# A change to a kernel

A Trainium2 kernel in raw Bass. Each change is traced through the code before it is run; then its result is given, and at the end why.

## The inputs

From the reference program:

~~~python
kernel_name = 'mk_early_fusion_d1_tok_img1024_r4_d7e3c1'
~~~

The reference program's inputs, by name, type and shape:

~~~text
x: float32 [32, 3, 96, 96]
txt: float32 [32, 77, 256]
L0_tok_W_lin: float32 [256, 768]
L0_tok_b_lin: float32 [256]
L0_tok_class_token: float32 [1, 1, 256]
L0_tok_position_embeddings: float32 [1, 37, 256]
L0_attn_Wq: float32 [256, 256]
L0_attn_Wk: float32 [256, 256]
L0_attn_Wv: float32 [256, 256]
L0_attn_Wo: float32 [256, 256]
L0_ffn_gate_w: float32 [8, 256]
L0_ffn_expert_w: float32 [8, 256, 256]
~~~

## The kernel

This version passes the check below. Parts that the changes do not touch are left out, as marked.

~~~python
from contextlib import ExitStack
import concourse.bass as bass
from concourse import mybir
F32 = mybir.dt.float32
F32R = mybir.dt.float32r
F16 = mybir.dt.float16
BF16 = mybir.dt.bfloat16
U32 = mybir.dt.uint32
ALU = mybir.AluOpType
ACT = mybir.ActivationFunctionType
AX_X = mybir.AxisListType.X
P = 128
D = 256
KD = D // P
B = 32
S = 114
WIN = 64
NPATCH = 36
FEAT = 768
KF = FEAT // P
HEADS = 16
DH = D // HEADS
NE = 8
GB = 4
PAIRS = B // 2
NG = B // GB
NREST = B * (S - WIN)
RT = NREST // P
RLAST = NREST - RT * P
CH = NE * D // 512
TXT_WIN = WIN - NPATCH - 1
EPS = 1e-5
def fusion_kernel(nc, xT, wlinT, embT, txt_win, rest, rest_last, wqkvo, gateT, expT, consts,
                  out_win, out_rest, out_rest_last):
    ctx = ExitStack()
    with ctx:
# ... lines 37 to 43 left out
        ident = const[:, 0:P]
        head_mask = const[:, P:P + 4]
        iota_e = const[:, P + 4:P + 4 + NE]
        eps_col = sb("eps_col", [P, 4])
        wlin = sb("wlin", [P, KF, D])
# ... lines 49 to 54 left out
        g_split = sb("g_split", [P, KD, NE, 2], F32R)
        e_raw = sb("e_raw", [P, KD, NE * D])
        e_hi = sb("e_hi", [P, KD, NE * D], F32R)
        e_lo = sb("e_lo", [P, KD, NE * D], F32R)
        win = sb("win", [P, PAIRS * D])
        rst = sb("rst", [P, (RT + 1) * D])
# ... lines 61 to 78 left out
        norm_2 = sb("norm_2", [P, 3, D])
        x2_hi = sb("x2_hi", [P, 3, KD, P], F32R)
        x2_lo = sb("x2_lo", [P, 3, KD, P], F32R)
        logit = sb("logit", [P, 3, NE])
        top8 = sb("top8", [P, 3, 8])
        topi = sb("topi", [P, 3, 8], U32)
        topf = sb("topf", [P, 3, 2])
        wexp = sb("wexp", [P, 3, 4])
        wsel = sb("wsel", [P, 3, 2, NE])
        wfull = sb("wfull", [P, 3, NE])
        ST1, STW = RT + 1, RT + 3
        NST = RT + 5
        bn = sb("bn", [P, NST, 6])
        mv = sb("mv", [P, NST, 2])
        ve = sb("ve", [P, NST])
        rstd = sb("rstd", [P, NST])
        negm = sb("negm", [P, NST])
        shift = sb("shift", [P, NST])
        SP_ = bank("score_bank", [P, 2, 512])
        O_ = bank("value_bank", [P, 8, 2, 2, DH])
        T_ = bank("norm_t_bank", [P, KD, P])
# ... lines 100 to 106 stand in the diff
            bn1 mv1 rstd1_ve rstd1_pow rstd1 norm1_ready x1T_done x1_hi_done x1_lo_done
            q_done q_taken k_done k_taken v_done v1_taken vr_ready v2_ready v3_ready
            score_done max_done exp_done inv_done
            pT_done pT_hi_done pT_lo_done pv_done attn_ready cT_done cT_hi_done cT_lo_done
            wo_done res_done bnw mvw rstdw_ve rstdw_pow rstdw
            rest_pad bnr mvr rstdr_ve rstdr_pow rstdr
            norm2_ready x2T_done x2_hi_done x2_lo_done
            logit_done top_val logit_taken index_done ex_done gi_done gd_done g0_done g1_done gm_done gs_done
            weights_ready chunk_done chunk_part chunk_used"""
        m = {n: sem(n) for n in names.split()}
        def wait(eng, name, value):
            if not (isinstance(value, int) and value <= 0):
                eng.wait_ge(m[name], value)
        def wait_apart(eng, name, value):
            if not isinstance(value, int):
                eng.wait_ge(m["consts_ready"], 1)
# ... lines 123 to 137 stand in the diff
            return is_at(s, 0)
        def attends(s):
            return not is_at(s, NG)
        def prepares(s):
            return not (is_at(s, NG) or is_at(s, NG - 1))
        def supersteps(eng, body):
            body(0)
            with eng.Fori(1, NG - 1) as s:
                body(s)
            body(NG - 1)
            body(NG)
        block = ctx.enter_context(nc.Block())
# ... lines 150 to 158 stand in the diff
                    sp.dma_start(win[WIN * b + NPATCH + 1:WIN * (b + 1), cols],
                                 txt_win[b, :, cols]).then_inc(m[name], 16)
# ... lines 161 to 168 stand in the diff
                sp.dma_start(xg[:], xT[s + 2] if isinstance(s, int) else
                             xT[bass.ds(s + 2, 1)].squeeze(0)).then_inc(m["d_x"], 16)
            def store_rest(x, r):
                wait(sp, "chunk_used", CH * (x + 1))
                sp.dma_start(out_rest[:, bass.ds(r * D, D)], rst_at(r)).then_inc(m["d_out"], 16)
            def store_win(x, t):
                wait(sp, "chunk_used", CH * (x + 1))
                sp.dma_start(out_win[:, bass.ds(t * D, D)], win_at(t)).then_inc(m["d_out"], 16)
            wait(sp, "emb_done", 1)
            sp.dma_start(xg[:], xT[1]).then_inc(m["d_x"], 16)
# ... lines 179 to 199 stand in the diff
            pool.memset(win[:], 0.0).then_inc(m["zeroed"], 1)
            pool.memset(hT[:], 0.0).then_inc(m["zeroed"], 1)
            pool.memset(eps_col[:, 0:1], EPS)
            pool.memset(eps_col[:, 1:2], -0.5)
            pool.memset(eps_col[:, 3:4], -1.0)
            pool.memset(eps_col[:, 2:3], 1.0).then_inc(m["consts_ready"], 1)
            pool.wait_ge(m["consts_ready"], 1)
            def inverse_deviation(kind, n, c):
                wait(pool, {"rstd1": "mv1", "rstdw": "mvw"}[kind], n + 1)
                pool.tensor_tensor(ve[:, c:c + 1], mv[:, c, 1:2], eps_col[:, 0:1],
                                   ALU.add).then_inc(m[kind + "_ve"], 1)
                wait(pool, kind + "_ve", n + 1)
                pool.tensor_tensor(rstd[:, c:c + 1], ve[:, c:c + 1], eps_col[:, 1:2],
                                   ALU.pow).then_inc(m[kind + "_pow"], 1)
                wait_apart(pool, kind + "_pow", n + 1)
                pool.tensor_scalar(shift[:, c:c + 1], mv[:, c, 0:1], -1.0,
                                   rstd[:, c:c + 1], ALU.mult, ALU.mult).then_inc(m[kind], 1)
            def inverse_deviation_rest(n, r0, r1):
                r = slice(r0, r1)
                def column(c):
                    return eps_col[:, c:c + 1].to_broadcast([P, r1 - r0])
                pool.wait_ge(m["mvr"], r1)
                pool.tensor_tensor(ve[:, r], mv[:, r, 1], column(0), ALU.add).then_inc(m["rstdr_ve"], 1)
                pool.tensor_tensor(negm[:, r], mv[:, r, 0], column(3), ALU.mult).then_inc(m["rstdr_ve"], 1)
                pool.wait_ge(m["rstdr_ve"], 2 * (n + 1))
# ... lines 225 to 247 stand in the diff
                wait(pool, "v2_ready", 2 * (g + 1))
                wait(pool, "vr_ready", 2 * (g + 1))
                for b in range(2):
                    h = slice(WIN * b, WIN * (b + 1))
                    pool.tensor_tensor(v_bd[2][h, :, b], v_rest[h], v_bd[1][h, :, b],
# ... lines 253 to 270 stand in the diff
                    inverse_deviation("rstd1", 2 * (s + 1), ST1)
# ... lines 272 to 277 stand in the diff
                    inverse_deviation("rstdw", 2 * s + 1, STW + 1)
# ... lines 279 to 314 stand in the diff
                for c in range(8):
                    i = act.activation(prob[:, c, b], SP_[:, b, WIN * c:WIN * (c + 1)], ACT.Exp,
                                       bias=neg_max[:, b, c:c + 1], accum_out=ssum[:, c, b:b + 1])
                if b == 1:
                    i.then_inc(m["exp_done"], 1)
            def prob_hi(t):
                wait(act, "pT_done", t + 1)
                copy(pT_hi[:].rearrange("p c q -> p (c q)"),
                     SP_[:].rearrange("p b n -> p (b n)")).then_inc(m["pT_hi_done"], 1)
            def context_hi(t):
                wait(act, "cT_done", t + 1)
                copy(cT_hi[:].rearrange("p h b q -> p b h q"),
                     U_[:, 0:D].rearrange("p (b h q) -> p b h q", b=2, h=2)).then_inc(m["cT_hi_done"], 1)
            def norm1_hi(g, j):
                wait(act, "x1T_done", 2 * g + j + 1)
                copy(x1_hi[:, :, P * j:P * (j + 1)], T_[:]).then_inc(m["x1_hi_done"], 1)
            def take_q(g):
                wait(act, "q_done", g + 1)
                if first(g):
                    act.wait_ge(m["patch_const"], 1)
                src = PR[:].rearrange("p (n q) -> p n q", q=WIN)
                for hs in range(2):
                    h = slice(WIN * hs, WIN * (hs + 1))
                    copy(q_bd[h].rearrange("p c b h q -> p (c b) h q")[:, :, hs], src[h],
                         scale=DH ** -0.5).then_inc(m["q_taken"], 1)
            def take_k(g):
                wait(act, "k_done", g + 1)
                src = PR[:].rearrange("p (n q) -> p n q", q=WIN)
                for hh in range(4):
                    copy(k_bd[:].rearrange("p c b h k -> p (c b) h k")[:, :, hh], src,
                         scale=head_mask[:, hh:hh + 1]).then_inc(m["k_taken"], 1)
            def take_v(g):
                wait(act, "v_done", g + 1)
                src = PR[:].rearrange("p (n d) -> p n d", d=32)
                for b in range(2):
                    h = slice(WIN * b, WIN * (b + 1))
                    copy(v_bd[0][h, :, b], src[h]).then_inc(m["v1_taken"], 1)
            def second_v_part(g):
                wait(act, "vr_ready", 2 * (g + 1))
# ... lines 354 to 365 stand in the diff
            act.wait_ge(m["d_gate"], 16)
            copy(g_split[:, :, :, 0], g_raw[:]).then_inc(m["gate_hi"], 1)
            norm1(0, 0)
# ... lines 369 to 381 stand in the diff
                norm2_hi(tile_no(s, 1), 1)
                if attends(s):
                    softmax_exp(2 * s, 0)
                    softmax_exp(2 * s, 1)
                gate_exp(tile_no(s, 1), 1)
                if attends(s):
# ... lines 388 to 399 stand in the diff
                    softmax_exp(2 * s + 1, 0)
                    context_hi(2 * s)
                norm2_hi(tile_no(s, 2), 2)
                if attends(s):
# ... lines 404 to 413 stand in the diff
                if attends(s):
                    norm2_win(1, 2 * s)
                if prepares(s):
                    take_v(s + 1)
                gate_exp(tile_no(s + 1, 0), 0)
                if attends(s):
                    context_hi(2 * s + 1)
# ... lines 421 to 452 stand in the diff
                    wait(dve, "chunk_used", CH * x + c)
# ... lines 454 to 461 stand in the diff
                        wait(dve, "chunk_part", CH * x + c + 1)
                i.then_inc(m["chunk_used"], 1)
            def take_embedding(g):
                wait(dve, "emb_done", g + 1)
                src = PR[:, 0:KD * GB * NPATCH].rearrange("p (c b n) -> p c b n", c=KD, b=GB)
                dve.tensor_tensor(hT[:, :, :, 0:NPATCH], src,
                                  patch_add[:].unsqueeze(2).to_broadcast([P, KD, GB, NPATCH]),
                                  ALU.add).then_inc(m["emb_added"], 1)
            def add_window(g, j):
                t = 2 * g + j
                wait(dve, "hT_done", t + 1)
                dve.tensor_tensor(win_at(t), U_[:, 0:D], win_at(t), ALU.add).then_inc(m["win_added"], 1)
            def window_stats(g, j):
                t = 2 * g + j
                wait_apart(dve, "win_added", t + 1)
                stats("1", t, ST1 + j, win_at(t))
            def norm1_lo(g, j):
                wait(dve, "x1_hi_done", 2 * g + j + 1)
                c = slice(P * j, P * (j + 1))
                dve.tensor_tensor(x1_lo[:, :, c], T_[:], x1_hi[:, :, c].bitcast(F32),
                                  ALU.subtract).then_inc(m["x1_lo_done"], 1)
# ... lines 483 to 490 left out
            def prob_lo(t):
                wait(dve, "pT_hi_done", t + 1)
                dve.tensor_tensor(pT_lo[:].rearrange("p c q -> p (c q)"), SP_[:].rearrange("p b n -> p (b n)"),
                                  pT_hi[:].rearrange("p c q -> p (c q)"), ALU.subtract).then_inc(m["pT_lo_done"], 1)
            def take_context(t):
                wait(dve, "pv_done", t + 1)
                wait(dve, "inv_done", t + 1)
                for hs in range(2):
                    h = slice(WIN * hs, WIN * (hs + 1))
                    dve.tensor_tensor(attn[h].rearrange("p b c d -> p c b d"), O_[h, :, :, hs],
                                      sinv[h].unsqueeze(3)
                                      .to_broadcast([WIN, 8, 2, DH]), ALU.mult).then_inc(m["attn_ready"], 1)
            def context_lo(t):
                wait(dve, "cT_hi_done", t + 1)
                dve.tensor_tensor(cT_lo[:].rearrange("p h b q -> p b h q"),
                                  U_[:, 0:D].rearrange("p (b h q) -> p b h q", b=2, h=2),
                                  cT_hi[:].rearrange("p h b q -> p b h q").bitcast(F32),
                                  ALU.subtract).then_inc(m["cT_lo_done"], 1)
            def add_attention(s, j):
                t = 2 * s + j
                wait(dve, "wo_done", t + 1)
                dve.tensor_tensor(win_at(t), U_[:, 0:D], win_at(t), ALU.add).then_inc(m["res_done"], 1)
                wait_apart(dve, "res_done", t + 1)
                stats("w", t, STW + j, win_at(t))
            def v_minus_first(g):
                wait(dve, "v1_taken", 2 * (g + 1))
                src = PR[:].rearrange("p (n d) -> p n d", d=32)
                for b in range(2):
                    h = slice(WIN * b, WIN * (b + 1))
                    dve.tensor_tensor(v_rest[h], src[h], v_bd[0][h, :, b], ALU.subtract).then_inc(m["vr_ready"], 1)
            pad = slice(RLAST, P)
            dve.memset(rst[pad, RT * D:(RT + 1) * D], 0.0).then_inc(m["rest_pad"], 1)
# ... lines 523 to 525 left out
            dve.wait_ge(m["d_embc"], 16)
            for c in range(KD):
                dve.tensor_scalar(patch_add[:, c], emb_add[:, c, 1:NPATCH + 1],
                                  emb_add[:, c, NPATCH + 1:NPATCH + 2], None, ALU.add)
            dve.wait_ge(m["zeroed"], 2)
            dve.tensor_tensor(hT[:, :, :, NPATCH:NPATCH + 1],
                              emb_add[:, :, 0:1].unsqueeze(2).to_broadcast([P, KD, GB, 1]),
# ... lines 533 to 546 stand in the diff
                dve.tensor_tensor(w_lo[:, w].rearrange("p a b c -> p (a b c)"),
                                  w_raw[:, w].rearrange("p a b c -> p (a b c)"),
                                  w_hi[:, w].rearrange("p a b c -> p (a b c)").bitcast(F32),
                                  ALU.subtract).then_inc(m["attw_lo"], 1)
            split_weights(0)
            dve.wait_ge(m["gate_hi"], 1)
            dve.tensor_tensor(g_split[:, :, :, 1], g_raw[:], g_split[:, :, :, 0].bitcast(F32),
                              ALU.subtract).then_inc(m["gate_lo"], 1)
# ... lines 555 to 573 stand in the diff
                if prepares(s):
                    take_embedding(s + 1)
                experts(x[0], 0, 0, acc[0])
                top_two(x[1], 1)
                if prepares(s):
                    add_window(s + 1, 0)
                experts(x[0], 0, 1, acc[0])
                if prepares(s):
                    window_stats(s + 1, 0)
                experts(x[0], 0, 2, acc[0])
                if prepares(s):
                    add_window(s + 1, 1)
                if attends(s):
                    prob_lo(2 * s)
                if prepares(s):
                    window_stats(s + 1, 1)
                if attends(s):
                    softmax_inverse(2 * s)
                experts(x[0], 0, 3, acc[0])
                experts(x[1], 1, 0, acc[1])
                if attends(s):
                    take_context(2 * s)
                if prepares(s):
                    norm1_lo(s + 1, 0)
                if attends(s):
                    softmax_max(2 * s + 1)
                if prepares(s):
                    norm1_lo(s + 1, 1)
                experts(x[1], 1, 1, acc[1])
                if attends(s):
                    context_lo(2 * s)
                norm2_lo(x[2], 2)
                experts(x[1], 1, 2, acc[1])
# ... lines 607 to 644 stand in the diff
                n = 0
                for (lh, ll), (rh, rl) in terms:
                    for lhs, rhs in ((lh, rh), (lh, rl), (ll, rh)):
# ... lines 648 to 676 stand in the diff
                i.then_inc(m["emb_done"], 1)
            def embed_back(g, j):
                wait(pe, "emb_added", g + 1)
                for c in range(KD):
                    i = pe.transpose(U_[:, P * c:P * (c + 1)],
                                     hT[:, c, 2 * j:2 * j + 2].rearrange("p b n -> p (b n)"), ident)
                i.then_inc(m["hT_done"], 1)
            def transpose_norm1(g, j):
                wait(pe, "norm1_ready", 2 * g + j + 1)
                for k in range(KD):
                    i = pe.transpose(T_[:, k], norm_1[:, j, P * k:P * (k + 1)], ident)
# ... lines 688 to 690 left out
            def project(g, n, name):
                for c in range(KD):
                    i = split_product(PR[:, 2 * P * c:2 * P * (c + 1)],
                                      [(w_pair(n, k, slice(P * c, P * (c + 1))), (x1_hi[:, k], x1_lo[:, k]))
                                       for k in range(KD)])
                i.then_inc(m[name], 1)
            def project_v(g):
                for j in range(2):
                    c = slice(P * j, P * (j + 1))
                    i = split_product(PR[:, D * j:D * (j + 1)],
                                      [((x1_hi[:, k, c], x1_lo[:, k, c]), w_pair(2, k, slice(0, D)))
                                       for k in range(KD)])
                i.then_inc(m["v_done"], 1)
            def scores(s, j):
# ... lines 705 to 708 left out
                for b in range(2):
                    for c in range(KD):
# ... lines 711 to 714 left out
            def transpose_prob(t):
                wait(pe, "exp_done", t + 1)
                pt = SP_[:].rearrange("p b (c q) -> p (b c) q", q=P)
                for c in range(8):
                    i = pe.transpose(pt[:, c], prob[:, c].rearrange("p b k -> p (b k)"), ident)
                i.then_inc(m["pT_done"], 1)
            def values(s, j):
# ... lines 722 to 725 left out
                for c in range(8):
                    terms = [(pT_hi, 0), (pT_hi, 1), (pT_hi, 2), (pT_lo, 0), (pT_lo, 1)]
                    for n, (pr, v) in enumerate(terms):
                        i = pe.matmul(O_[:, c].rearrange("p b h d -> p (b h d)"), pr[:, c],
                                      v_bd[v][:, 8 * j + c].rearrange("p b d -> p (b d)"),
                                      start=(n == 0), stop=(n == len(terms) - 1))
                i.then_inc(m["pv_done"], 1)
            def transpose_context(t):
                wait(pe, "attn_ready", 2 * (t + 1))
                for b in range(2):
                    i = pe.transpose(U_[:, P * b:P * (b + 1)], attn[:, b].rearrange("p c d -> p (c d)"), ident)
                i.then_inc(m["cT_done"], 1)
            def project_out(t):
                wait(pe, "cT_lo_done", t + 1)
# ... lines 740 to 749 stand in the diff
            wait(pe, "x2_lo_done", 1)
            transpose_norm1(0, 0)
# ... lines 752 to 767 stand in the diff
                g = s + 1
                if attends(s):
                    scores(s, 0)
                wait(pe, "x2_lo_done", x[1])
                transpose_norm2(x[1], 1)
# ... lines 773 to 781 stand in the diff
                else:
                    wait(pe, "res_done", 2 * s)
                logits(x[1], 1)
                experts(x[0], 0, 1)
                if prepares(s):
                    wait(pe, "logit_taken", x[1] + 1)
                    embed_back(g, 0)
                experts(x[0], 0, 2)
                if prepares(s):
                    wait(pe, "win_added", 2 * g + 1)
                    embed_back(g, 1)
                if attends(s):
                    transpose_prob(2 * s)
                experts(x[0], 0, 3)
                experts(x[1], 1, 0)
                if attends(s):
                    values(s, 0)
                if prepares(s):
                    wait(pe, "x2_lo_done", x[1] + 1)
                    transpose_norm1(g, 0)
                if attends(s):
                    scores(s, 1)
                if prepares(s):
                    wait(pe, "x1_lo_done", 2 * g + 1)
                    transpose_norm1(g, 1)
                experts(x[1], 1, 1)
                if attends(s):
                    if prepares(s):
                        wait(pe, "win_added", 2 * g + 2)
                    else:
                        wait(pe, "logit_taken", x[1] + 1)
# ... lines 813 to 816 left out
                else:
                    wait(pe, "x2_lo_done", x[2])
                transpose_norm2(x[2], 2)
                experts(x[1], 1, 2)
                if attends(s):
                    project_out(2 * s)
                experts(x[1], 1, 3)
                if attends(s):
                    wait(pe, "res_done", 2 * s + 1)
                else:
                    wait(pe, "logit_taken", x[1] + 1)
                logits(x[2], 2)
                if attends(s):
                    transpose_prob(2 * s + 1)
                if prepares(s):
                    wait(pe, "q_taken", 2 * (g + 1))
                    project(g, 1, "k_done")
                experts(x[2], 2, 0)
                if attends(s):
                    values(s, 1)
                wait(pe, "x2_lo_done", nx)
                transpose_norm2(nx, 0)
                if prepares(s):
                    wait(pe, "k_taken", 4 * (g + 1))
                    project_v(g)
                wait(pe, "logit_taken", nx)
                logits(nx, 0)
                experts(x[2], 2, 1)
                if attends(s):
                    wait(pe, "logit_taken", nx + 1)
                    transpose_context(2 * s + 1)
                experts(x[2], 2, 2)
                if attends(s):
# ... lines 850 to 868 stand in the diff
    import concourse.bacc as bacc
    from concourse.bass_utils import run_bass_kernel_spmd
# ... lines 871 to 874 left out
    xT = x.reshape(NG, GB, 3, 6, 16, 6, 16).transpose(0, 2, 4, 6, 1, 3, 5).reshape(NG, KF, P, GB * NPATCH)
    pos = np.asarray(L0_tok_position_embeddings)[0]
    text_in = txt[:, :TXT_WIN].reshape(PAIRS, 2, TXT_WIN, D).transpose(1, 2, 0, 3).reshape(2, TXT_WIN, PAIRS * D)
    rest = txt[:, TXT_WIN:].reshape(NREST, D)
# ... lines 879 to 881 left out
    consts = np.concatenate([np.eye(P, dtype=np.float32), heads,
                             np.tile(np.arange(NE, dtype=np.float32), (P, 1))], axis=1)
    ins = {
        "xT": np.ascontiguousarray(xT.transpose(0, 2, 1, 3)),
        "wlinT": chunks(np.asarray(L0_tok_W_lin).T),
# ... lines 887 to 889 left out
        "rest": np.ascontiguousarray(rest[:RT * P].reshape(RT, P, D).transpose(1, 0, 2).reshape(P, RT * D)),
        "rest_last": np.ascontiguousarray(rest[RT * P:]),
        "wqkvo": np.ascontiguousarray(np.stack([chunks(w) for w in (L0_attn_Wq, L0_attn_Wk, wv, wo)], axis=1)),
        "gateT": chunks(np.asarray(L0_ffn_gate_w).T),
        "expT": chunks(np.asarray(L0_ffn_expert_w).transpose(2, 0, 1).reshape(D, NE * D)),
        "consts": consts,
    }
    outs = {"out_win": (P, PAIRS * D), "out_rest": (P, RT * D), "out_rest_last": (RLAST, D)}
# ... lines 898 to 906 left out
~~~

## The check

Each version is built for the chip and then run in the instruction-level simulator with its race detector on. The run must end, and the outputs must be finite and agree with the reference within bounds. A version can fail by a data race, a semaphore race, a deadlock, NaN or inf, wrong values, a read of memory that it has not written, or a refusal by the build. The simulator fills memory that was never written with NaN and refuses most reads of bytes that still belong to an earlier tile.

## Change 1, to the kernel above

~~~diff
--- before.py
+++ after.py
@@ -100,7 +100,7 @@
         U_ = bank("small_bank", [P, 512])
         PR = bank("proj_bank", [P, 512])
         XB = [bank(f"expert_bank{n}", [P, 512]) for n in range(2)]
-        names = """d_const d_wlin d_embc d_x d_txt0 d_txt d_rest0 d_rest d_attwqk d_attw d_gate d_exp d_out
+        names = """d_const d_wlin0 d_wlin1 d_embc d_x d_txt0 d_txt d_rest0 d_rest d_attwqk d_attw d_gate d_exp0 d_exp1 d_out
             zeroed consts_ready patch_const
             attw_hi attw_lo gate_hi gate_lo exp_hi exp_lo_a exp_lo_b
             emb_done emb_added hT_done win_added
@@ -123,15 +123,13 @@
             wait(eng, name, value)
         def win_at(t):
             return win[:, bass.ds(t * D, D)]
-        def rst_at(r, rows=P):
-            return rst[0:rows, bass.ds(r * D, D)]
+        def rst_at(r):
+            return rst[:, bass.ds(r * D, D)]
         def tile_no(s, slot):
-            return 3 * s + slot
-        R_FIRST = NG + 1
-        R_TAIL = NG + 3
-        X_TAIL = 3 * (NG + 1)
-        def tail(r):
-            return X_TAIL + r - R_TAIL, (r - R_TAIL) % 3, P if r < RT else RLAST
+            return 3 * s + 1 + slot
+        def rest_of(s):
+            return 1 if is_at(s, 0) else s + 3
+        REST_A, REST_B = 2, 4
         def is_at(s, n):
             return isinstance(s, int) and s == n
         def first(s):
@@ -150,9 +148,9 @@
         @block.sync
         def _(sp):
             sp.dma_start(xg[:], xT[0]).then_inc(m["d_x"], 16)
-            for k in range(2):
-                h = slice(KF // 2 * k, KF // 2 * (k + 1))
-                sp.dma_start(wlin[:, h], wlinT[:, h]).then_inc(m["d_wlin"], 16)
+            for c in range(KD):
+                sp.dma_start(wlin[:, :, P * c:P * (c + 1)],
+                             wlinT[:, :, P * c:P * (c + 1)]).then_inc(m[f"d_wlin{c}"], 16)
             sp.wait_ge(m["zeroed"], 1)
             for cols, name in ((slice(0, 2 * D), "d_txt0"), (slice(2 * D, PAIRS * D), "d_txt")):
                 for b in range(2):
@@ -161,8 +159,8 @@
                 if name == "d_txt0":
                     sp.dma_start(w_raw[:, 2:4], wqkvo[:, 2:4]).then_inc(m["d_attw"], 16)
                     for k in range(KD):
-                        sp.dma_start(e_raw[:, k], expT[:, k]).then_inc(m["d_exp"], 16)
-                    sp.dma_start(rst[:, D:RT * D], rest[:, D:RT * D]).then_inc(m["d_rest"], 16)
+                        sp.dma_start(e_raw[:, k], expT[:, k]).then_inc(m[f"d_exp{k}"], 16)
+                    sp.dma_start(rst[:, REST_A * D:RT * D], rest[:, REST_A * D:RT * D]).then_inc(m["d_rest"], 16)
             sp.dma_start(rst[0:RLAST, RT * D:(RT + 1) * D], rest_last).then_inc(m["d_rest"], 16)
             def load_patches(s):
                 wait(sp, "emb_done", s + 2)
@@ -179,21 +177,20 @@
             def superstep(s):
                 if not (is_at(s, NG - 2) or is_at(s, NG - 1) or is_at(s, NG)):
                     load_patches(s)
-                store_rest(tile_no(s, 0), s)
+                store_rest(tile_no(s, 0), rest_of(s))
                 for n in (1, 2):
                     if first(s):
-                        store_rest(tile_no(s, n), R_FIRST + n - 1)
+                        store_rest(tile_no(s, n), 1 + n)
                     else:
                         store_win(tile_no(s, n), 2 * s - 3 + n)
+            store_rest(0, 0)
             superstep(0)
             with sp.Fori(1, NG - 2) as s:
                 superstep(s)
             for s in (NG - 2, NG - 1, NG):
                 superstep(s)
-            for r in range(R_TAIL, RT):
-                store_rest(tail(r)[0], r)
-            wait(sp, "chunk_used", CH * (tail(RT)[0] + 1))
-            sp.dma_start(out_rest_last, rst_at(RT, RLAST)).then_inc(m["d_out"], 16)
+            wait(sp, "chunk_used", CH * (tile_no(NG + 1, 0) + 1))
+            sp.dma_start(out_rest_last, rst[0:RLAST, RT * D:(RT + 1) * D]).then_inc(m["d_out"], 16)
             sp.wait_ge(m["d_out"], 16 * (PAIRS + RT + 1))
         @block.gpsimd
         def _(pool):
@@ -225,23 +222,23 @@
                 pool.tensor_tensor(rstd[:, r], ve[:, r], column(1), ALU.pow).then_inc(m["rstdr_pow"], 1)
                 pool.wait_ge(m["rstdr_pow"], n + 1)
                 pool.tensor_tensor(shift[:, r], negm[:, r], rstd[:, r], ALU.mult).then_inc(m["rstdr"], 1)
-            def gate(x, slot, rows=P):
-                e, den, w0, w1 = (wexp[0:rows, slot, n:n + 1] for n in range(4))
+            def gate(x, slot):
+                e, den, w0, w1 = (wexp[:, slot, n:n + 1] for n in range(4))
                 wait(pool, "ex_done", x + 1)
-                pool.tensor_tensor(den, e, eps_col[0:rows, 2:3], ALU.add).then_inc(m["gd_done"], 1)
+                pool.tensor_tensor(den, e, eps_col[:, 2:3], ALU.add).then_inc(m["gd_done"], 1)
                 wait_apart(pool, "index_done", x + 1)
-                pool.tensor_copy(topf[0:rows, slot], topi[0:rows, slot, 0:2]).then_inc(m["gi_done"], 1)
+                pool.tensor_copy(topf[:, slot], topi[:, slot, 0:2]).then_inc(m["gi_done"], 1)
                 wait(pool, "gd_done", x + 1)
-                pool.tensor_tensor(w0, den, eps_col[0:rows, 3:4], ALU.pow).then_inc(m["g0_done"], 1)
+                pool.tensor_tensor(w0, den, eps_col[:, 3:4], ALU.pow).then_inc(m["g0_done"], 1)
                 wait(pool, "g0_done", x + 1)
                 pool.tensor_tensor(w1, e, w0, ALU.mult).then_inc(m["g1_done"], 1)
                 wait_apart(pool, "g1_done", x + 1)
                 wait(pool, "gi_done", x + 1)
                 for n, w in enumerate((w0, w1)):
-                    pool.tensor_scalar(wsel[0:rows, slot, n], iota_e[0:rows], topf[0:rows, slot, n:n + 1], w,
+                    pool.tensor_scalar(wsel[:, slot, n], iota_e[:], topf[:, slot, n:n + 1], w,
                                        ALU.is_equal, ALU.mult).then_inc(m["gm_done"], 1)
                 wait(pool, "gm_done", 2 * (x + 1))
-                pool.tensor_tensor(wfull[0:rows, slot], wsel[0:rows, slot, 0], wsel[0:rows, slot, 1],
+                pool.tensor_tensor(wfull[:, slot], wsel[:, slot, 0], wsel[:, slot, 1],
                                    ALU.add).then_inc(m["weights_ready"], 1)
             def last_v_part(g, before, count):
                 wait(pool, before, count)
@@ -253,18 +250,19 @@
                                        ALU.subtract).then_inc(m["v3_ready"], 1)
                     wait(pool, "v3_ready", 2 * g + b + 1)
             pool.wait_ge(m["d_const"], 16)
-            inverse_deviation_rest(0, 0, 1)
+            inverse_deviation_rest(0, 0, REST_A)
             inverse_deviation("rstd1", 0, ST1)
             inverse_deviation("rstd1", 1, ST1 + 1)
-            inverse_deviation_rest(1, 1, RT + 1)
-            gate(0, 0)
             pool.wait_ge(m["exp_hi"], 2)
-            for n in range(4):
+            for n in range(2, 4):
                 c = slice(n * 512, (n + 1) * 512)
                 pool.tensor_tensor(e_lo[:, 1, c], e_raw[:, 1, c], e_hi[:, 1, c].bitcast(F32),
                                    ALU.subtract).then_inc(m["exp_lo_b"], 1)
+            gate(0, 2)
+            gate(1, 0)
+            inverse_deviation_rest(1, REST_A, REST_B)
             pool.wait_ge(m["patch_const"], 1)
-            last_v_part(0, "exp_lo_b", 4)
+            last_v_part(0, "rstdr", 2)
             def superstep(s):
                 gate(tile_no(s, 1), 1)
                 if prepares(s):
@@ -272,6 +270,8 @@
                     inverse_deviation("rstd1", 2 * (s + 1) + 1, ST1 + 1)
                 if attends(s):
                     inverse_deviation("rstdw", 2 * s, STW)
+                if first(s):
+                    inverse_deviation_rest(2, REST_B, RT + 1)
                 gate(tile_no(s, 2), 2)
                 gate(tile_no(s + 1, 0), 0)
                 if attends(s):
@@ -279,36 +279,34 @@
                 if prepares(s):
                     last_v_part(s + 1, "rstdw", 2 * s + 2)
             supersteps(pool, superstep)
-            for r in range(R_TAIL, RT):
-                gate(*tail(r + 1))
         @block.scalar
         def _(act):
             act.dma_start(const[:], consts).then_inc(m["d_const"], 16)
             act.dma_start(emb_add[:], embT).then_inc(m["d_embc"], 16)
-            act.dma_start(rst[:, 0:D], rest[:, 0:D]).then_inc(m["d_rest0"], 16)
+            act.dma_start(rst[:, 0:REST_A * D], rest[:, 0:REST_A * D]).then_inc(m["d_rest0"], 16)
             act.dma_start(w_raw[:, 0:2], wqkvo[:, 0:2]).then_inc(m["d_attwqk"], 16)
             act.dma_start(g_raw[:], gateT).then_inc(m["d_gate"], 16)
             def copy(out, in_, **kw):
                 return act.activation(out, in_, ACT.Copy, **kw)
-            def normalise(out, src, n, rows=P):
-                return act.activation(out, src, ACT.Identity, scale=rstd[0:rows, bass.ds(n, 1)],
-                                      bias=shift[0:rows, bass.ds(n, 1)])
+            def normalise(out, src, n):
+                return act.activation(out, src, ACT.Identity, scale=rstd[:, bass.ds(n, 1)],
+                                      bias=shift[:, bass.ds(n, 1)])
             def norm1(g, j):
                 wait(act, "rstd1", 2 * g + j + 1)
                 normalise(norm_1[:, j], win_at(2 * g + j), ST1 + j).then_inc(m["norm1_ready"], 1)
             def norm2_win(slot, t):
                 wait(act, "rstdw", t + 1)
                 normalise(norm_2[:, slot], win_at(t), STW + slot - 1).then_inc(m["norm2_ready"], 1)
-            def norm2_rest(slot, r, rows=P):
-                wait(act, "rstdr", 1 if is_at(r, 0) else 2)
-                normalise(norm_2[0:rows, slot], rst_at(r, rows), r, rows).then_inc(m["norm2_ready"], 1)
-            def norm2_hi(x, slot, rows=P):
+            def norm2_rest(slot, r):
+                wait(act, "rstdr", (1 if r < REST_A else 2 if r < REST_B else 3) if isinstance(r, int) else 3)
+                normalise(norm_2[:, slot], rst_at(r), r).then_inc(m["norm2_ready"], 1)
+            def norm2_hi(x, slot):
                 wait(act, "x2T_done", x + 1)
-                copy(x2_hi[:, slot, :, 0:rows], T_[:, :, 0:rows]).then_inc(m["x2_hi_done"], 1)
-            def gate_exp(x, slot, rows=P):
+                copy(x2_hi[:, slot, :], T_[:, :]).then_inc(m["x2_hi_done"], 1)
+            def gate_exp(x, slot):
                 wait(act, "top_val", x + 1)
-                act.activation(wexp[0:rows, slot, 0:1], top8[0:rows, slot, 0:1], ACT.Exp, scale=-1.0,
-                               bias=top8[0:rows, slot, 1:2]).then_inc(m["ex_done"], 1)
+                act.activation(wexp[:, slot, 0:1], top8[:, slot, 0:1], ACT.Exp, scale=-1.0,
+                               bias=top8[:, slot, 1:2]).then_inc(m["ex_done"], 1)
             def softmax_exp(t, b):
                 if b == 0:
                     wait(act, "max_done", t + 1)
@@ -354,12 +352,13 @@
                 for b in range(2):
                     h = slice(WIN * b, WIN * (b + 1))
                     copy(v_bd[1][h, :, b], v_rest[h]).then_inc(m["v2_ready"], 1)
-            norm2_rest(0, 0)
+            norm2_rest(2, 0)
+            norm2_rest(0, 1)
             act.wait_ge(m["d_attwqk"], 16)
             copy(w_hi[:, 0:2].rearrange("p a b c -> p (a b c)"),
                  w_raw[:, 0:2].rearrange("p a b c -> p (a b c)")).then_inc(m["attw_hi"], 1)
             act.wait_ge(m["d_const"], 16)
-            norm2_hi(0, 0)
+            norm2_hi(0, 2)
             act.wait_ge(m["d_attw"], 16)
             copy(w_hi[:, 2:4].rearrange("p a b c -> p (a b c)"),
                  w_raw[:, 2:4].rearrange("p a b c -> p (a b c)")).then_inc(m["attw_hi"], 1)
@@ -369,13 +368,16 @@
             norm1(0, 1)
             norm1_hi(0, 0)
             norm1_hi(0, 1)
-            act.wait_ge(m["d_exp"], 16 * KD)
+            act.wait_ge(m["d_exp0"], 16)
             copy(e_hi[:, 0], e_raw[:, 0]).then_inc(m["exp_hi"], 1)
+            norm2_hi(1, 0)
+            act.wait_ge(m["d_exp1"], 16)
+            copy(e_hi[:, 1], e_raw[:, 1]).then_inc(m["exp_hi"], 1)
             take_q(0)
-            copy(e_hi[:, 1], e_raw[:, 1]).then_inc(m["exp_hi"], 1)
-            gate_exp(0, 0)
+            gate_exp(0, 2)
             take_k(0)
-            norm2_rest(1, R_FIRST)
+            gate_exp(1, 0)
+            norm2_rest(1, 2)
             take_v(0)
             second_v_part(0)
             def superstep(s):
@@ -388,12 +390,12 @@
                     prob_hi(2 * s)
                 if prepares(s):
                     norm1(s + 1, 0)
-                    norm1(s + 1, 1)
                 if first(s):
-                    norm2_rest(2, R_FIRST + 1)
+                    norm2_rest(2, 3)
                 else:
                     norm2_win(2, 2 * s - 1)
                 if prepares(s):
+                    norm1(s + 1, 1)
                     norm1_hi(s + 1, 0)
                     norm1_hi(s + 1, 1)
                 if attends(s):
@@ -404,10 +406,10 @@
                     softmax_exp(2 * s + 1, 1)
                 if prepares(s):
                     take_q(s + 1)
+                norm2_rest(0, rest_of(s + 1))
                 if attends(s):
                     prob_hi(2 * s + 1)
                 gate_exp(tile_no(s, 2), 2)
-                norm2_rest(0, R_TAIL if is_at(s, NG) else s + 1)
                 if prepares(s):
                     take_k(s + 1)
                 norm2_hi(tile_no(s + 1, 0), 0)
@@ -421,32 +423,27 @@
                 if prepares(s):
                     second_v_part(s + 1)
             supersteps(act, superstep)
-            for r in range(R_TAIL, RT):
-                x, slot, rows = tail(r + 1)
-                norm2_rest(slot, r + 1, rows)
-                norm2_hi(x, slot, rows)
-                gate_exp(x, slot, rows)
         @block.vector
         def _(dve):
-            def stats(kind, n, slot, src, rows=P):
+            def stats(kind, n, slot, src):
                 bn_sem, mv_sem = {"1": ("bn1", "mv1"), "w": ("bnw", "mvw"), "r": ("bnr", "mvr")}[kind]
-                dve.bn_stats(bn[0:rows, slot], src).then_inc(m[bn_sem], 1)
+                dve.bn_stats(bn[:, slot], src).then_inc(m[bn_sem], 1)
                 wait_apart(dve, bn_sem, n + 1)
-                dve.bn_aggr(mv[0:rows, slot], bn[0:rows, slot]).then_inc(m[mv_sem], 1)
-            def norm2_lo(x, slot, rows=P):
+                dve.bn_aggr(mv[:, slot], bn[:, slot]).then_inc(m[mv_sem], 1)
+            def norm2_lo(x, slot):
                 wait(dve, "x2_hi_done", x + 1)
-                dve.tensor_tensor(x2_lo[:, slot, :, 0:rows], T_[:, :, 0:rows],
-                                  x2_hi[:, slot, :, 0:rows].bitcast(F32), ALU.subtract).then_inc(m["x2_lo_done"], 1)
-            def top_two(x, slot, rows=P):
+                dve.tensor_tensor(x2_lo[:, slot, :], T_[:, :],
+                                  x2_hi[:, slot, :].bitcast(F32), ALU.subtract).then_inc(m["x2_lo_done"], 1)
+            def top_two(x, slot):
                 wait(dve, "logit_done", x + 1)
-                lg = logit[0:rows, slot]
-                dve.reduce_sum(lg, U_[0:rows, 0:2 * NE].rearrange("p (e n) -> p e n", n=2),
+                lg = logit[:, slot]
+                dve.reduce_sum(lg, U_[:, 0:2 * NE].rearrange("p (e n) -> p e n", n=2),
                                AX_X).then_inc(m["logit_taken"], 1)
                 wait_apart(dve, "logit_taken", x + 1)
-                dve.max(top8[0:rows, slot], lg).then_inc(m["top_val"], 1)
+                dve.max(top8[:, slot], lg).then_inc(m["top_val"], 1)
                 wait_apart(dve, "top_val", x + 1)
-                dve.max_index(topi[0:rows, slot], top8[0:rows, slot], lg).then_inc(m["index_done"], 1)
-            def experts(x, slot, c, acc, rows=P):
+                dve.max_index(topi[:, slot], top8[:, slot], lg).then_inc(m["index_done"], 1)
+            def experts(x, slot, c, acc):
                 if c == 0:
                     wait(dve, "weights_ready", x + 1)
                 else:
@@ -454,8 +451,8 @@
                 wait(dve, "chunk_done", CH * x + c + 1)
                 for n in range(2):
                     e = 2 * c + n
-                    i = dve.scalar_tensor_tensor(out=acc, in0=XB[c % 2][0:rows, D * n:D * (n + 1)],
-                                                 scalar=wfull[0:rows, slot, e:e + 1], in1=acc,
+                    i = dve.scalar_tensor_tensor(out=acc, in0=XB[c % 2][:, D * n:D * (n + 1)],
+                                                 scalar=wfull[:, slot, e:e + 1], in1=acc,
                                                  op0=ALU.mult, op1=ALU.add)
                     if n == 0:
                         i.then_inc(m["chunk_part"], 1)
@@ -533,14 +530,15 @@
                               emb_add[:, :, NPATCH + 2:].unsqueeze(2).to_broadcast([P, KD, GB, 1]),
                               ALU.add).then_inc(m["patch_const"], 1)
             dve.wait_ge(m["d_rest0"], 16)
-            stats("r", 0, 0, rst_at(0))
+            for r in range(REST_A):
+                stats("r", r, r, rst_at(r))
             dve.wait_ge(m["patch_const"], 1)
             take_embedding(0)
             dve.wait_ge(m["d_txt0"], 32)
             for j in range(2):
                 add_window(0, j)
                 window_stats(0, j)
-            norm2_lo(0, 0)
+            norm2_lo(0, 2)
             def split_weights(n):
                 w = slice(2 * n, 2 * n + 2)
                 dve.wait_ge(m["attw_hi"], n + 1)
@@ -555,19 +553,30 @@
             for j in range(2):
                 norm1_lo(0, j)
             split_weights(1)
-            dve.wait_ge(m["d_rest"], 32)
-            dve.wait_ge(m["rest_pad"], 1)
-            for r in range(1, RT + 1):
-                stats("r", r, r, rst_at(r))
-            top_two(0, 0)
             dve.wait_ge(m["exp_hi"], 1)
             dve.tensor_tensor(e_lo[:, 0], e_raw[:, 0], e_hi[:, 0].bitcast(F32),
                               ALU.subtract).then_inc(m["exp_lo_a"], 1)
+            norm2_lo(1, 0)
+            top_two(0, 2)
+            dve.wait_ge(m["exp_hi"], 2)
+            c = slice(0, 1024)
+            dve.tensor_tensor(e_lo[:, 1, c], e_raw[:, 1, c], e_hi[:, 1, c].bitcast(F32),
+                              ALU.subtract).then_inc(m["exp_lo_a"], 1)
+            top_two(1, 0)
+            dve.wait_ge(m["d_rest"], 32)
+            for r in range(REST_A, REST_B):
+                stats("r", r, r, rst_at(r))
+            experts(0, 2, 0, rst_at(0))
+            experts(0, 2, 1, rst_at(0))
             v_minus_first(0)
+            experts(0, 2, 2, rst_at(0))
+            experts(0, 2, 3, rst_at(0))
             dve.wait_ge(m["d_txt"], 32)
+            dve.wait_ge(m["rest_pad"], 1)
             def superstep(s):
                 x = [tile_no(s, n) for n in range(3)]
-                acc = [rst_at(s)] + [rst_at(R_FIRST + n) if first(s) else win_at(2 * s - 2 + n) for n in range(2)]
+                acc = [rst_at(rest_of(s))] + [rst_at(2 + n) if first(s) else win_at(2 * s - 2 + n)
+                                              for n in range(2)]
                 if attends(s):
                     softmax_max(2 * s)
                 norm2_lo(x[1], 1)
@@ -607,38 +616,36 @@
                 if attends(s):
                     add_attention(s, 0)
                 experts(x[1], 1, 3, acc[1])
+                if first(s):
+                    for r in range(REST_B, RT + 1):
+                        stats("r", r, r, rst_at(r))
                 top_two(x[2], 2)
                 if attends(s):
                     prob_lo(2 * s + 1)
                     softmax_inverse(2 * s + 1)
                 experts(x[2], 2, 0, acc[2])
-                if attends(s):
+                if prepares(s):
+                    norm2_lo(tile_no(s + 1, 0), 0)
                     take_context(2 * s + 1)
-                norm2_lo(tile_no(s + 1, 0), 0)
-                top_two(tile_no(s + 1, 0), 0)
-                if prepares(s):
+                    top_two(tile_no(s + 1, 0), 0)
                     v_minus_first(s + 1)
-                if attends(s):
                     context_lo(2 * s + 1)
-                experts(x[2], 2, 1, acc[2])
+                    experts(x[2], 2, 1, acc[2])
+                else:
+                    norm2_lo(tile_no(s + 1, 0), 0)
+                    experts(x[2], 2, 1, acc[2])
+                    if attends(s):
+                        take_context(2 * s + 1)
+                    top_two(tile_no(s + 1, 0), 0)
+                    if attends(s):
+                        context_lo(2 * s + 1)
                 experts(x[2], 2, 2, acc[2])
                 if attends(s):
                     add_attention(s, 1)
                 experts(x[2], 2, 3, acc[2])
             supersteps(dve, superstep)
-            for r in range(R_TAIL, RT + 1):
-                x, slot, rows = tail(r)
-                acc = rst_at(r, rows)
-                more = r < RT
-                experts(x, slot, 0, acc, rows)
-                if more:
-                    nx, nslot, nrows = tail(r + 1)
-                    norm2_lo(nx, nslot, nrows)
-                experts(x, slot, 1, acc, rows)
-                if more:
-                    top_two(nx, nslot, nrows)
-                experts(x, slot, 2, acc, rows)
-                experts(x, slot, 3, acc, rows)
+            for c in range(CH):
+                experts(tile_no(NG + 1, 0), 0, c, rst_at(RT))
         @block.tensor
         def _(pe):
             def split_product(out, terms, count=None):
@@ -648,29 +655,31 @@
                         n += 1
                         i = pe.matmul(out, lhs, rhs, start=(n == 1), stop=(n == 3 * len(terms)))
                 return i
-            def transpose_norm2(x, slot, rows=P):
+            def transpose_norm2(x, slot):
                 wait(pe, "norm2_ready", x + 1)
                 for k in range(KD):
-                    i = pe.transpose(T_[:, k, 0:rows], norm_2[0:rows, slot, P * k:P * (k + 1)],
-                                     ident[0:rows, 0:rows])
+                    i = pe.transpose(T_[:, k], norm_2[:, slot, P * k:P * (k + 1)],
+                                     ident[:])
                 i.then_inc(m["x2T_done"], 1)
-            def x2(slot, k, rows):
-                return x2_hi[:, slot, k, 0:rows], x2_lo[:, slot, k, 0:rows]
-            def logits(x, slot, rows=P):
+            def x2(slot, k):
+                return x2_hi[:, slot, k], x2_lo[:, slot, k]
+            def logits(x, slot):
                 wait(pe, "x2_lo_done", x + 1)
-                terms = [(part, k) for k in range(KD) for part in x2(slot, k, rows)]
+                terms = [(part, k) for k in range(KD) for part in x2(slot, k)]
                 for n, (part, k) in enumerate(terms):
-                    i = pe.matmul(U_[0:rows, 0:2 * NE], part, g_split[:, k].rearrange("p e n -> p (e n)"),
+                    i = pe.matmul(U_[:, 0:2 * NE], part, g_split[:, k].rearrange("p e n -> p (e n)"),
                                   start=(n == 0), stop=(n == len(terms) - 1))
                 i.then_inc(m["logit_done"], 1)
-            def experts(x, slot, c, rows=P):
+            def experts(x, slot, c):
                 wait(pe, "chunk_used", CH * x + c - 1)
                 w = slice(512 * c, 512 * (c + 1))
-                split_product(XB[c % 2][0:rows], [(x2(slot, k, rows), (e_hi[:, k, w], e_lo[:, k, w]))
+                split_product(XB[c % 2][:], [(x2(slot, k), (e_hi[:, k, w], e_lo[:, k, w]))
                                                   for k in range(KD)]).then_inc(m["chunk_done"], 1)
             def embed(g):
                 wait(pe, "d_x", 16 * (g + 1))
                 for c in range(KD):
+                    if is_at(g, 0):
+                        pe.wait_ge(m[f"d_wlin{c}"], 16)
                     for k in range(KF):
                         i = pe.matmul(PR[:, GB * NPATCH * c:GB * NPATCH * (c + 1)], wlin[:, k, P * c:P * (c + 1)],
                                       xg[:, k], start=(k == 0), stop=(k == KF - 1))
@@ -740,10 +749,9 @@
                 split_product(U_[:, 0:D],
                               [((cT_hi[:, h].rearrange("p b q -> p (b q)"), cT_lo[:, h].rearrange("p b q -> p (b q)")),
                                 w_pair(3, h, slice(0, D))) for h in range(2)]).then_inc(m["wo_done"], 1)
-            pe.wait_ge(m["d_wlin"], 32)
             embed(0)
             pe.wait_ge(m["d_const"], 16)
-            transpose_norm2(0, 0)
+            transpose_norm2(0, 2)
             for j in range(2):
                 wait(pe, "win_added", j)
                 embed_back(0, j)
@@ -752,16 +760,25 @@
             wait(pe, "x1_lo_done", 1)
             transpose_norm1(0, 1)
             wait(pe, "x1_lo_done", 2)
+            transpose_norm2(1, 0)
             pe.wait_ge(m["attw_lo"], 1)
             project(0, 0, "q_done")
             pe.wait_ge(m["gate_lo"], 1)
             wait(pe, "win_added", 2)
-            logits(0, 0)
+            logits(0, 2)
+            wait(pe, "logit_taken", 1)
+            logits(1, 0)
             wait(pe, "q_taken", 2)
             project(0, 1, "k_done")
+            pe.wait_ge(m["exp_lo_a"], 2)
+            pe.wait_ge(m["exp_lo_b"], 2)
+            experts(0, 2, 0)
+            experts(0, 2, 1)
             wait(pe, "k_taken", 4)
             pe.wait_ge(m["attw_lo"], 2)
             project_v(0)
+            experts(0, 2, 2)
+            experts(0, 2, 3)
             def superstep(s):
                 x = [tile_no(s, n) for n in range(3)]
                 nx = tile_no(s + 1, 0)
@@ -773,9 +790,6 @@
                 if prepares(s):
                     wait(pe, "vr_ready", 2 * g)
                     embed(g)
-                if first(s):
-                    pe.wait_ge(m["exp_lo_a"], 1)
-                    pe.wait_ge(m["exp_lo_b"], 4)
                 experts(x[0], 0, 0)
                 if first(s):
                     wait(pe, "logit_taken", x[1])
@@ -850,19 +864,8 @@
                     project_out(2 * s + 1)
                 experts(x[2], 2, 3)
             supersteps(pe, superstep)
-            for r in range(R_TAIL, RT + 1):
-                x, slot, rows = tail(r)
-                more = r < RT
-                experts(x, slot, 0, rows)
-                if more:
-                    wait(pe, "x2_lo_done", x + 1)
-                    transpose_norm2(*tail(r + 1))
-                experts(x, slot, 1, rows)
-                if more:
-                    wait(pe, "logit_taken", x + 1)
-                    logits(*tail(r + 1))
-                experts(x, slot, 2, rows)
-                experts(x, slot, 3, rows)
+            for c in range(CH):
+                experts(tile_no(NG + 1, 0), 0, c)
 def kernel(x, txt, L0_tok_W_lin, L0_tok_b_lin, L0_tok_class_token, L0_tok_position_embeddings,
            L0_attn_Wq, L0_attn_Wk, L0_attn_Wv, L0_attn_Wo, L0_ffn_gate_w, L0_ffn_expert_w):
     import numpy as np
~~~

### Trace

1. Hunks in order.
- Names: `d_wlin` and `d_exp` each split in two.
- Helpers: `rst_at` loses rows; `tile_no` becomes `3 * s + 1 + slot`; `rest_of`, `REST_A, REST_B = 2, 4` are new; `tail` goes.
- SP: wlin loaded by column half, expert halves on own semaphores, rest tiles 2..11 on `d_rest`, `store_rest(0, 0)` added, tail stores removed.
- Pool: `gate` on full rows; rest deviations in three batches; e_lo columns 1024..2047 only; tail gates removed.
- ACT: tile 0 in slot 2, tile 1 in slot 0; norm2 calls reordered.
- DVE: rest stats in batches 0-1, 2-3, 4-12; prelude experts for tile 0; end of superstep reordered; one final tile.
- PE: the same tiles in T_, U_, XB; exp waits moved to the prelude.

2. Constants: NG=8, NREST=1600, RT=12, RLAST=64, CH=4. Tile 0 is rest 0. At s=0, x=1,2,3 are rest 1,2,3. At s=1, x=4,5,6 are rest 4, win 0, win 1. At s=8, x=25,26,27 are rest 11, win 14, win 15. Last, `tile_no(9, 0)`=28 is rest_of(9)=12, the padded tile. All 29 are covered once. Stores: 12 rest, 16 win, one last, matching `16 * (PAIRS + RT + 1)`.

3. Does every rest tile load before it is read? Tiles 0,1 come by ACT's DMA, and `d_rest0` is waited before stats 0,1. Tiles 2..12 need `d_rest` 32, two DMAs, waited by DVE before stats 2. Rows 64..127 of tile 12 are zeroed under `rest_pad`, waited before superstep 0. Both ranges meet at `REST_A * D`, with no gap.

4. Do full-row operations on tile 12 make NaN? The pad is zero, so variance is 0 and `ve` is EPS; normalised rows are zero, logits zero, exp(0)=1 and den=2. All finite, and only `rst[0:RLAST, ...]` is stored.

5. Rest counts. Pool waits `mvr` at r1 = 2, 4, 13, and DVE raises it by one per tile in that order. `rstdr_ve` targets are 2, 4, 6, `rstdr_pow` 1, 2, 3. ACT waits rstdr 1 for r<2, 2 for r<4, otherwise 3. `last_v_part(0, "rstdr", 2)` follows the second batch, so its own count reaches 2.

6. Expert weights. ACT copies e_hi half 0 after `d_exp0` and half 1 after `d_exp1`. DVE writes e_lo half 0, then columns 0..1023 of half 1: exp_lo_a=2. Pool writes chunks n=2,3: exp_lo_b=2. PE waits `exp_lo_a` 2 and `exp_lo_b` 2 before `experts(0, 2, 0)`, so removing both waits from superstep 0 loses nothing. For wlin, `embed(0)` waits `d_wlin{c}` 16 before each column half.

7. Prelude as a possible deadlock. PE: embed, transpose tile 0, embed_back, norm1 transposes, transpose tile 1, q, logits 0, logits 1, k, experts 0,1, v, experts 2,3. ACT's `norm2_hi(1, 0)` follows norm1_hi and e_hi half 0, needing only PE work ahead of q. DVE's `top_two(0, 2)` follows norm2_lo(1,0). Its `exp_hi` 2 wait is met by ACT ahead of `take_q(0)`. `gate_exp(0, 2)` gets top_val 1; Pool gates 0 and 1 follow. ACT's `norm2_rest(1, 2)` needs rstdr 2, hence mvr 4, and those stats stand ahead of DVE's experts. DVE then halts at `v_minus_first(0)` for v1_taken; PE reaches `project_v(0)` after chunks 0,1, whose chunk_used waits are -1 and 0. PE chunk 2 needs chunk_used 1, already given by DVE. The circle does not form.

8. T_ and U_ in the prelude. T_ is reused for tile 1 after `wait(pe, "x1_lo_done", 2)`; the next use in superstep 0 waits x2_lo_done x[1]=2, covering tile 1. U_: win_added 2, logits 0, `wait(pe, "logit_taken", 1)`, logits 1; superstep 0 then waits logit_taken 2. Matmuls complete in program order, which the Trainium skill's TensorE page states, so the final increment of each group is adequate.

9. Slot reuse with the new start. Tile 3 reuses slot 2 of tile 0. PE transposes tile 3 after all experts of tile 0, so ACT's x2_hi write behind x2T_done 4 cannot overtake those reads. DVE experts for tile 0 waited weights_ready 1, hence its ACT and Pool reads of top8, wexp and topi are finished before `top_two(3, 2)`. wfull slot 2 is rewritten by gate(3), behind DVE work later than experts(0). norm_2 slot 2 is rewritten after ACT's `norm2_hi(0, 2)`.

10. Could superstep 0 hang on the third batch? ACT's moved `norm2_rest(0, 4)` stands before `prob_hi(1)` and needs mvr 13. DVE's stats 4..12 follow `add_attention(0, 0)` and experts(x[1],3). Those need context_hi(0), norm2_hi(x[2]) and softmax_exp(1, 0), all ahead of the stall on ACT, plus PE `project_out(0)` and `experts(x[1], 1, 3)`, both before PE's `transpose_prob(1)`. Pool's third batch precedes gate(x[2]), but DVE's stats need only gate(x[1]). The chain unwinds. The PE lines 813 to 816 are left out and unchanged.

11. Moved norm2_rest at s=4: rest_of(5)=8 goes to norm_2 slot 0 as tile 16. Its previous reader, the transpose of tile 13, was waited through `norm2_hi` at s=3. norm2_ready order stays 15, 16, 17. Moving `norm1(s + 1, 1)` behind the slot 2 call needs only already reachable deviations.

12. DVE end of superstep, s=4: `norm2_lo(16)` needs PE's transpose after `values(4, 1)`, which depends on earlier prob_lo, not on the moved take_context. take_context then precedes top_two, while PE's logits(16) do not wait for attn_ready. PE's transpose_context needs logit_taken 17 and attn_ready, both before context_lo. At s=7, `experts(x[2], 2, 1)` is first: PE issues that chunk before transpose_context, and its logits need only norm2_lo(25) and logit_taken 25. At s=8 nx=28, with gate, norm2_hi and logits all inside the superstep; final experts need weights_ready 29.

13. SP: `store_rest(0, 0)` waits chunk_used 4, from the prelude, whose patch group 1 load is already issued. `load_patches(0)` afterwards serves group 2, so the delay cannot block embed(1). The last store waits 4*29=116, the full count.

14. Shapes: `x2_hi[:, slot, :]` is [128,2,128] against T_ [128,2,128]; experts write a full 512-column bank. No PSUM operand goes to Pool.

15. Weighing: counts, banks and slots close. The riskiest access is ACT's early `norm2_rest(0, rest_of(s + 1))` at s=0, closed by the rstdr 3 wait with stats 4..12 ahead of `top_two(x[2], 2)`. The forecast is that the version passes; residual doubt lies in the omitted PE lines.

Verdict before the run: it passes the check (chance of passing: 86 in 100).

### Result

The version passed the check.

## Why change 1 passed

A near version deadlocked:

~~~text
DeadlockException: Deadlock detected!
simulate(): machine quiescent with 36 timeline(s) still parked — deadlock:
  core 0 I-1059: parked on SemWait { wait: SyncWait { sync_type: semaphore, id: 136, ant_name: Some("x1_hi_done"), wait_mode: sem_ge_imm, wait_value: Some(3), wait_reg: None }, receive_overhead_ns: 7 }
  core 0 I-1912: parked on SemWait { wait: SyncWait { sync_type: semaphore, id: 134, ant_name: Some("norm1_ready"), wait_mode: sem_ge_imm, wait_value: Some(3), wait_reg: None }, receive_overhead_ns: 29 }
[cut]
~~~

From that version to this one:

~~~diff
--- before.py
+++ after.py
@@ -266,11 +266,11 @@
             def superstep(s):
                 gate(tile_no(s, 1), 1)
+                if prepares(s):
+                    inverse_deviation("rstd1", 2 * (s + 1), ST1)
+                    inverse_deviation("rstd1", 2 * (s + 1) + 1, ST1 + 1)
+                if attends(s):
+                    inverse_deviation("rstdw", 2 * s, STW)
                 if first(s):
                     inverse_deviation_rest(2, REST_B, RT + 1)
-                if prepares(s):
-                    inverse_deviation("rstd1", 2 * (s + 1), ST1)
-                    inverse_deviation("rstd1", 2 * (s + 1) + 1, ST1 + 1)
-                if attends(s):
-                    inverse_deviation("rstdw", 2 * s, STW)
                 gate(tile_no(s, 2), 2)
                 gate(tile_no(s + 1, 0), 0)
~~~

The fragile place is Pool's in-order queue in superstep 0. `inverse_deviation_rest(2, REST_B, RT + 1)` waits `mvr` 13. DVE raises that count only after stats 4 to 12, which stand behind `norm1_lo(1, 0)`, `add_attention(0, 0)` and `experts(x[1], 1, 3, acc[1])`.

`norm1_lo(1, 0)` waits `x1_hi_done` 2*1+0+1 = 3. That count needs PE's `transpose_norm1(1, 0)`, which waits `norm1_ready` 3, which needs ACT's `norm1(1, 0)`, which waits `rstd1` 3. Pool issues that increment in `inverse_deviation("rstd1", 2 * (s + 1), ST1)`. In this version that line precedes the rest batch, so DVE can reach the stats. Its other Pool needs there are also issued ahead of the rest batch: `rstd1` 4, for `norm1_lo(1, 1)`, by the next line, and `weights_ready` 3 by the earlier `gate(tile_no(s, 1), 1)`. The `rstdw` call ahead needs only `mvw` 1 from `add_attention(0, 0)`, which also precedes the stats.

The near version put the rest batch first: Pool waits for DVE, DVE for ACT's `norm1_hi(1, 0)`, that for PE, PE for ACT's `norm1(1, 0)` and that for Pool. I-1059 is parked on `x1_hi_done` 3 and I-1912 on `norm1_ready` 3, likely DVE's and PE's links; the other parked waits are cut.

The rule comes from the code: a wait must not stand, on an in-order queue, ahead of an increment that its own producer needs. The simulator pass shows nothing about a chip run; that is not run.

The trace in hindsight. The forecast was right. Step 10 decided it: it asked whether the third batch could hang superstep 0 and said that the stats need only `gate(x[1])`; step 15 adds that they precede `top_two(x[2], 2)`. It did not follow DVE's `norm1_lo(1, 0)` back to Pool's `rstd1` 3, the order that the near version broke; step 11 says only "already reachable deviations". The reasons are therefore incomplete.

One claim in step 10 is false: DVE's stats do not need only `gate(x[1])` from Pool, since `norm1_lo(1, 0)` and `norm1_lo(1, 1)` ahead of them also need Pool's `rstd1` 3 and 4. The pass settles, for the simulator, the doubt about omitted PE lines in steps 10 and 15, and the full-row treatment of tile 12 in step 4. Steps 10 and 15 rested partly on those lines.

To carry over. When a batch with a wait is moved into another engine's steady loop, list what the batch's producer must finish first, and check that every increment it needs from the waiting queue is issued ahead of the batch.
